# A change to a kernel

A Trainium2 kernel in Tile for eight cores. Each change is traced through the code before it is run; then its result is given, and at the end why.

## The inputs

From the reference program:

~~~python
kernel_name = 'mk_conv_preact_d2_conv_nchw256_r2_dc9fe8'
~~~

The reference program's inputs, by name, type and shape, before any split over the cores:

~~~text
x: bfloat16 [2, 128, 128, 128]
L0_conv_Wa: bfloat16 [128, 128]
L0_conv_ba: bfloat16 [128]
L0_conv_Wb: bfloat16 [128, 128]
L0_conv_bb: bfloat16 [128]
L0_conv_Wg: bfloat16 [128, 128]
L0_conv_bg: bfloat16 [128]
L0_conv_Wo: bfloat16 [128, 128]
L0_conv_bo: bfloat16 [128]
L1_conv_w_off: bfloat16 [18, 128, 3, 3]
L1_conv_b_off: bfloat16 [18]
L1_conv_w_def: bfloat16 [128, 128, 3, 3]
~~~

## The kernel

This version passes the check below. Lines that stand in the diff are not repeated here, as marked.

~~~python
from concourse import bass, mybir
from concourse.masks import make_identity
BF = mybir.dt.bfloat16
F32 = mybir.dt.float32
ACT = mybir.ActivationFunctionType
ALU = mybir.AluOpType
H = 128
W = 128
# ... lines 9 to 23 stand in the diff
    nc = tc.nc
    x = ins["x"]
    out = outs[0]
    with (
        tc.sbuf_pool(name="const", bufs=1) as const,
        tc.sbuf_pool(name="keep", bufs=1) as keep,
        tc.psum_pool(name="psum", bufs=1) as psum,
    ):
        def ps_f(name):
# ... lines 33 to 288 stand in the diff
~~~

## The check

Each version is built for the chip and then run in the instruction-level simulator with its race detector on. The run must end, and the outputs must be finite and agree with the reference within bounds. A version can fail by a data race, a semaphore race, a deadlock, NaN or inf, wrong values, a read of memory that it has not written, or a refusal by the build. The simulator fills memory that was never written with NaN and refuses most reads of bytes that still belong to an earlier tile. Tile gives a tile its slot at its first write; tiles of one tag take their slots in the order in which the code first writes them, while other ready work may be reordered; a deadlock over slots is found when the kernel is built.

## Change 1, to the kernel above

~~~diff
--- before.py
+++ after.py
@@ -9,15 +9,18 @@
 C = 128
 CL = 16
 RQ = 32
-HALO = 3
-RS = RQ + 2 * HALO
-NST = 4
-RT = RS + NST
-ZW = 3 + 132 + 3
+RS = RQ + 6
+ZW = 138
 NBX = 22
+NB = 23
+GP = 4 * NB
+GB = GP - 1
+ZPB = 10 * NB + 2
 NCLS = 24
 WIN = 120
+MTS = 153
 RAD = 2
+EPS = 1e-5
 def input_shard_spec():
     return {"x": (None, ("core_a", "core_b", "hbm"), None, None)}
 def kernel(tc, ins, outs):
@@ -33,256 +36,401 @@
             return psum.tile([128, 512], F32, name=name, tag="f", bufs=5)
         def ps_t(name):
             return psum.tile([128, 1024], BF, name=name, tag="t", bufs=3)
-        ident = const.tile([128, 128], BF, name="ident")
-        make_identity(nc, ident[:])
         stage0 = tc.sbuf_pool(name="stage0", bufs=1)
         s0 = stage0.__enter__()
         xin = s0.tile([128, 2, CL, W], BF, name="xin")
-        qs = [nc.sync, nc.scalar]
         for g in range(4):
             for b in range(2):
-                qs[b].dma_start(
+                nc.sync.dma_start(
                     out=xin[:, b, 4 * g:4 * g + 4, :],
                     in_=x[b, 4 * g:4 * g + 4, :, :].rearrange("c h w -> h c w"),
                 )
         wts = const.tile([128, 4, 128], BF, name="wts")
-        for i, n in enumerate(["Wa", "Wb", "Wg", "Wo"]):
-            nc.gpsimd.dma_start(out=wts[:, i, :], in_=ins["L0_conv_" + n][:, :])
         bias = const.tile([128, 3], BF, name="bias")
+        bbc = const.tile([128, 128], BF, name="bbc")
+        boff = const.tile([1, 18], BF, name="boff")
+        w18 = s0.tile([18, C, 9], BF, name="w18")
+        wdn = s0.tile([128, C, 9], BF, name="wdn")
+        for i, n in enumerate(["Wa", "Wg", "Wb"]):
+            nc.scalar.dma_start(out=wts[:, i, :], in_=ins["L0_conv_" + n][:, :])
         for i, n in enumerate(["ba", "bg", "bo"]):
-            nc.gpsimd.dma_start(out=bias[:, i:i + 1], in_=ins["L0_conv_" + n][:].unsqueeze(1))
-        bbc = const.tile([128, 128], BF, name="bbc")
-        nc.gpsimd.dma_start(out=bbc[:], in_=ins["L0_conv_bb"][:].partition_broadcast(128))
-        wl = tc.sbuf_pool(name="wl", bufs=1)
-        wlp = wl.__enter__()
-        w18 = wlp.tile([18, C, 9], BF, name="w18")
-        nc.gpsimd.dma_start(out=w18[:], in_=ins["L1_conv_w_off"][:, :, :, :].rearrange("j c a b -> j c (a b)"))
-        wdn = wlp.tile([128, C, 9], BF, name="wdn")
-        nc.gpsimd.dma_start(out=wdn[:], in_=ins["L1_conv_w_def"][:, :, :, :].rearrange("o c a b -> o c (a b)"))
-        boff = const.tile([1, 18], BF, name="boff")
-        nc.gpsimd.dma_start(out=boff[:], in_=ins["L1_conv_b_off"][:].unsqueeze(0))
-        z = keep.tile([128, RS, ZW], BF, name="z")
-        nc.gpsimd.memset(z[:], 0.0)
-        x1c = keep.tile([128, RQ, W], BF, name="x1c")
-        osb = keep.tile([128, RQ, W], BF, name="osb")
-        mts = [keep.tile([88, 24, 146], BF, name="mt%d" % i) for i in range(3)]
-        for t in mts:
-            nc.gpsimd.memset(t[:], 0.0)
+            nc.scalar.dma_start(out=bias[:, i:i + 1], in_=ins["L0_conv_" + n][:].unsqueeze(1))
+        nc.scalar.dma_start(out=bbc[:], in_=ins["L0_conv_bb"][:].partition_broadcast(128))
+        nc.scalar.dma_start(out=wts[:, 3, :], in_=ins["L0_conv_Wo"][:, :])
+        nc.sync.dma_start(out=w18[:], in_=ins["L1_conv_w_off"][:, :, :, :].rearrange("j c a b -> j c (a b)"))
+        nc.sync.dma_start(out=boff[:], in_=ins["L1_conv_b_off"][:].unsqueeze(0))
+        nc.sync.dma_start(out=wdn[:], in_=ins["L1_conv_w_def"][:, :, :, :].rearrange("o c a b -> o c (a b)"))
+        ident = const.tile([128, 128], BF, name="ident")
+        make_identity(nc, ident[:])
         ones = const.tile([128, 128], F32, name="ones")
         nc.vector.memset(ones[:], 1.0 / 128.0)
+        warm = const.tile([128, 1], BF, name="warm")
+        nc.vector.memset(warm[:], 0.0)
+        nc.scalar.activation(warm[:], warm[:], ACT.Sigmoid)
+        mts = [keep.tile([GB, NCLS * MTS], BF, name="mt%d" % i) for i in range(2)]
+        for t in mts:
+            nc.vector.memset(t[:], 0.0)
         e0 = const.tile([128, 128], BF, name="e0")
         nc.vector.memset(e0[:], 0.0)
         nc.vector.memset(e0[0:1, :], 1.0)
-        brow = const.tile([128, NCLS, 18], BF, name="brow")
-        nc.vector.memset(brow[:], 0.0)
-        nc.vector.tensor_copy(brow[0:1, :, :], boff[:].unsqueeze(1).to_broadcast([1, NCLS, 18]))
+        z = keep.tile([128, 40, ZW], BF, name="z")
+        zp = keep.tile([128, 24, ZPB], BF, name="zp")
+        x1c = keep.tile([128, RQ, W], BF, name="x1c")
+        osb = keep.tile([128, RQ, W], BF, name="osb")
+        x1t = s0.tile([128, 3 + 2 * H + 3, CL], BF, name="x1t")
         dcol = const.tile([128, 5], F32, name="dcol")
+        mhalf = const.tile([128, 8], F32, name="mhalf")
+        nc.gpsimd.memset(mhalf[:], -0.5)
         for d in range(5):
             nc.gpsimd.memset(dcol[:, d:d + 1], float(RAD - d))
-        mhalf = const.tile([128, 8], F32, name="mhalf")
-        nc.gpsimd.memset(mhalf[:], -0.5)
-        woff = const.tile([128, 9, 18], BF, name="woff")
-        pt = ps_t("pw")
-        for k in range(9):
-            nc.tensor.transpose(pt[:, k * 18:(k + 1) * 18], w18[:, :, 8 - k], ident[0:18, 0:18])
-        nc.vector.tensor_copy(woff[:].rearrange("c k j -> c (k j)"), pt[:, 0:162])
-        wd = const.tile([128, 9, 128], BF, name="wd")
-        for h in range(2):
-            pt = ps_t("pw")
-            n = 5 if h == 0 else 4
-            for k in range(n):
-                nc.tensor.transpose(pt[:, k * 128:(k + 1) * 128], wdn[:, :, h * 5 + k], ident[:])
-            nc.vector.tensor_copy(wd[:, h * 5:h * 5 + n, :].rearrange("c k o -> c (k o)"), pt[:, 0:n * 128])
-        x1t = s0.tile([128, 2, CL, 3 + H + 3], BF, name="x1t")
-        nc.gpsimd.memset(x1t[:, :, :, 0:3], -1.0e30)
-        nc.gpsimd.memset(x1t[:, :, :, 131:134], -1.0e30)
-        send = s0.tile([128, 8, RT, CL], BF, name="send")
-        recv = s0.tile([128, 8, RT, CL], BF, name="recv")
-        stat2 = keep.tile([128, 8, 2], F32, name="stat2")
+        nc.gpsimd.memset(x1t[:, 0:3, :], 0.0)
+        nc.gpsimd.memset(x1t[:, 259:262, :], 0.0)
+        recv = s0.tile([128, 8, RS * CL], BF, name="recv")
+        NSR = 8
+        ssend = s0.tile([128, 8, NSR, CL], BF, name="ssend")
+        srecv = s0.tile([128, 8, NSR * CL], BF, name="srecv")
+        stat1 = const.tile([128, 8, 2], F32, name="stat1")
+        stat2 = const.tile([128, 8, 2], F32, name="stat2")
+        sc1 = const.tile([128, 2, 8], F32, name="sc1")
+        sc2 = const.tile([128, 2, 8], F32, name="sc2")
         with tc.sbuf_pool(name="l0", bufs=2) as l0:
-            def combine(mv, n, eps):
-                st = l0.tile([128, n, 2], F32, name="st%d" % n)
-                nc.vector.tensor_copy(st[:, :, 0:1], mv[:, :, 0:1])
-                nc.vector.tensor_tensor(st[:, :, 1:2], mv[:, :, 0:1], mv[:, :, 0:1], op=ALU.mult)
-                nc.vector.tensor_tensor(st[:, :, 1:2], st[:, :, 1:2], mv[:, :, 1:2], op=ALU.add)
+            def combine(mv, u0, n, sc, negmean):
+                me, va = mv[:, u0:u0 + n, 0], mv[:, u0:u0 + n, 1]
+                sq = l0.tile([128, 8], F32, name="sq")
+                nc.vector.tensor_tensor(sq[:, 0:n], me, me, op=ALU.mult)
+                nc.vector.tensor_tensor(va, sq[:, 0:n], va, op=ALU.add)
                 ps = ps_f("pst")
-                nc.tensor.matmul(ps[:, 0:2 * n], lhsT=ones[:], rhs=st[:].rearrange("p n s -> p (n s)"), start=True, stop=True)
-                gm = l0.tile([128, n, 2], F32, name="gm%d" % n)
-                nc.vector.tensor_copy(gm[:].rearrange("p n s -> p (n s)"), ps[:, 0:2 * n])
-                sc = l0.tile([128, n, 3], F32, name="sc%d" % n)
-                nc.vector.tensor_tensor(sc[:, :, 2:3], gm[:, :, 0:1], gm[:, :, 0:1], op=ALU.mult)
-                nc.vector.tensor_tensor(sc[:, :, 2:3], gm[:, :, 1:2], sc[:, :, 2:3], op=ALU.subtract)
-                nc.vector.tensor_scalar(sc[:, :, 2:3], sc[:, :, 2:3], 0.0, eps, op0=ALU.max, op1=ALU.add)
-                nc.gpsimd.tensor_tensor(sc[:, :, 0], sc[:, :, 2], mhalf[:, 0:n], op=ALU.pow)
-                nc.vector.scalar_tensor_tensor(sc[:, :, 1:2], gm[:, :, 0:1], -1.0, sc[:, :, 0:1], op0=ALU.mult, op1=ALU.mult)
-                return sc
-            for g in range(4):
-                mv = l0.tile([128, 2, 2], F32, name="mv")
+                nc.tensor.matmul(ps[:, 0:2 * n], lhsT=ones[:], rhs=mv[:, u0:u0 + n, :].rearrange("p n s -> p (n s)"), start=True, stop=True)
+                gm = l0.tile([128, 16], F32, name="gm")
+                nc.vector.tensor_copy(gm[:, 0:2 * n], ps[:, 0:2 * n])
+                gv = gm[:, 0:2 * n].rearrange("p (n s) -> p n s", s=2)
+                nc.vector.scalar_tensor_tensor(sq[:, 0:n], gv[:, :, 0], -1.0, gv[:, :, 0], op0=ALU.mult, op1=ALU.mult)
+                nc.vector.scalar_tensor_tensor(sq[:, 0:n], sq[:, 0:n], EPS, gv[:, :, 1], op0=ALU.add, op1=ALU.add)
+                nc.vector.tensor_scalar(sq[:, 0:n], sq[:, 0:n], EPS, None, op0=ALU.max)
+                nc.gpsimd.tensor_tensor(sc[:, 0, u0:u0 + n], sq[:, 0:n], mhalf[:, 0:n], op=ALU.pow)
+                if negmean:
+                    nc.vector.tensor_scalar(sc[:, 1, u0:u0 + n], gv[:, :, 0], -1.0, None, op0=ALU.mult)
+                else:
+                    nc.vector.scalar_tensor_tensor(
+                        sc[:, 1, u0:u0 + n], gv[:, :, 0], -1.0, sc[:, 0, u0:u0 + n], op0=ALU.mult, op1=ALU.mult)
+            def xu(u):
+                return xin[:, u % 2, 4 * (u // 2):4 * (u // 2) + 4, :]
+            def stats1(u):
+                bs = l0.tile([128, 6], F32, name="bs")
+                nc.vector.bn_stats(bs[:], xu(u).rearrange("p c w -> p (c w)"))
+                nc.vector.bn_aggr(stat1[:, u, :], bs[:])
+            live = {}
+            def stage_a(u):
+                ptr = ps_t("ptr")
+                for j in range(4):
+                    nc.tensor.transpose(ptr[:, j * 128:(j + 1) * 128], xu(u)[:, j, :], ident[:])
+                pT = l0.tile([128, 512], BF, name="pT")
+                nc.vector.tensor_scalar(pT[:], ptr[:, 0:512], sc1[:, 0, u:u + 1], sc1[:, 1, u:u + 1], op0=ALU.mult, op1=ALU.add)
+                live[u] = [pT]
+            def stage_b(u):
+                pT, = live[u]
+                pa = ps_f("pa")
+                nc.tensor.matmul(pa[:], lhsT=wts[:, 0, :], rhs=pT[:], start=True, stop=True)
+                pb = ps_f("pb")
+                for j in range(4):
+                    nc.tensor.matmul(pb[:, j * 128:(j + 1) * 128], lhsT=pT[:, j * 128:(j + 1) * 128], rhs=wts[:, 2, :], start=True, stop=True)
+                pg = ps_f("pg")
+                nc.tensor.matmul(pg[:], lhsT=wts[:, 1, :], rhs=pT[:], start=True, stop=True)
+                aT = l0.tile([128, 512], BF, name="aT")
+                nc.scalar.activation(aT[:], pa[:], ACT.Identity, bias=bias[:, 0:1])
+                bm = l0.tile([128, 4, 128], BF, name="bm")
+                pbv = pb[:].rearrange("p (c l) -> p c l", c=4)
+                if u % 2:
+                    nc.scalar.activation(bm[:], pbv, ACT.Copy)
+                else:
+                    nc.vector.tensor_copy(bm[:], pbv)
+                gT = l0.tile([128, 512], BF, name="gT")
+                nc.scalar.activation(gT[:], pg[:], ACT.Sigmoid, bias=bias[:, 1:2])
+                live[u] = [aT, bm, gT]
+            def stage_c(u):
+                aT, bm, gT = live[u]
+                pab = ps_f("pab")
+                nc.tensor.matmul(pab[:], lhsT=bbc[:], rhs=aT[:], start=True, stop=False)
+                for j in range(4):
+                    nc.tensor.matmul(pab[:, j * 128:(j + 1) * 128], lhsT=bm[:, j, :], rhs=aT[:, j * 128:(j + 1) * 128], start=False, stop=(j == 3))
+                m = l0.tile([128, 512], BF, name="m")
+                nc.vector.tensor_tensor(m[:], pab[:], gT[:], op=ALU.mult)
+                live[u] = [m]
+            def stage_d(u):
+                m, = live.pop(u)
+                b, g = u % 2, u // 2
+                po = ps_f("po")
+                nc.tensor.matmul(po[:], lhsT=wts[:, 3, :], rhs=m[:], start=True, stop=False)
+                for j in range(4):
+                    nc.tensor.matmul(po[:, j * 128:(j + 1) * 128], lhsT=xu(u)[:, j, :], rhs=ident[:], start=False, stop=(j == 3))
+                nc.scalar.activation(
+                    x1t[:, 3 + 128 * b:131 + 128 * b, 4 * g:4 * g + 4].rearrange("p h c -> p c h"),
+                    po[:].rearrange("p (c h) -> p c h", c=4), ACT.Identity, bias=bias[:, 2:3])
+                bs2 = l0.tile([128, 6], F32, name="bs2")
+                nc.vector.bn_stats(bs2[:], po[:])
+                nc.vector.bn_aggr(stat2[:, u, :], bs2[:])
+                nc.vector.tensor_tensor(stat2[:, u, 0:1], stat2[:, u, 0:1], bias[:, 2:3], op=ALU.add)
+            for t in range(11):
+                if t == 0:
+                    stats1(0)
+                    stats1(1)
+                    combine(stat1, 0, 2, sc1, False)
+                if t == 1:
+                    for u in range(2, 8):
+                        stats1(u)
+                    combine(stat1, 2, 6, sc1, False)
+                if t >= 2 and t - 2 < 8:
+                    stage_c(t - 2)
+                if t < 8:
+                    stage_a(t)
+                if t >= 1 and t - 1 < 8:
+                    stage_b(t - 1)
+                if t >= 3:
+                    stage_d(t - 3)
+                if t == 8:
+                    combine(stat2, 0, 6, sc2, True)
+            with tc.collective(replica_groups=[list(range(8))], shared_outs=[recv[:], srecv[:]], sems=2) as cc:
+                xs = x1t[:, 0:38, :]
+                src = bass.AP(tensor=xs.tensor, offset=xs.offset, ap=[list(xs.ap[0]), [32 * CL, 8], [1, RS * CL]])
+                inc0 = cc.remote_dma_broadcast_einops(recv[:], src, remote_sem=cc.sems[0], rearrange="R p S f -> S p R f")
+                combine(stat2, 6, 2, sc2, True)
+                nc.gpsimd.memset(ssend[:], 0.0)
                 for b in range(2):
-                    bs = l0.tile([128, 6], F32, name="bs")
-                    nc.vector.bn_stats(bs[:], xin[:, b, 4 * g:4 * g + 4, :].rearrange("p c w -> p (c w)"))
-                    nc.vector.bn_aggr(mv[:, b, :], bs[:])
-                sc = combine(mv, 2, 1e-5)
-                for b in range(2):
-                    ptr = ps_t("ptr")
-                    for j in range(4):
-                        nc.tensor.transpose(ptr[:, j * 128:(j + 1) * 128], xin[:, b, 4 * g + j, :], ident[:])
-                    pT = l0.tile([128, 512], BF, name="pT")
-                    nc.vector.tensor_scalar(pT[:], ptr[:, 0:512], sc[:, b, 0:1], sc[:, b, 1:2], op0=ALU.mult, op1=ALU.add)
-                    pa = ps_f("pa")
-                    nc.tensor.matmul(pa[:], lhsT=wts[:, 0, :], rhs=pT[:], start=True, stop=True)
-                    pb = ps_f("pb")
-                    for j in range(4):
-                        nc.tensor.matmul(pb[:, j * 128:(j + 1) * 128], lhsT=pT[:, j * 128:(j + 1) * 128], rhs=wts[:, 1, :], start=True, stop=True)
-                    pg = ps_f("pg")
-                    nc.tensor.matmul(pg[:], lhsT=wts[:, 2, :], rhs=pT[:], start=True, stop=True)
-                    aT = l0.tile([128, 512], BF, name="aT")
-                    nc.scalar.activation(aT[:], pa[:], ACT.Identity, bias=bias[:, 0:1])
-                    bm = l0.tile([128, 4, 128], BF, name="bm")
-                    nc.vector.tensor_tensor(bm[:], pb[:].rearrange("p (c l) -> p c l", c=4), bbc[:].unsqueeze(1).to_broadcast([128, 4, 128]), op=ALU.add)
-                    gT = l0.tile([128, 512], BF, name="gT")
-                    nc.scalar.activation(gT[:], pg[:], ACT.Sigmoid, bias=bias[:, 1:2])
-                    pab = ps_f("pab")
-                    for j in range(4):
-                        nc.tensor.matmul(pab[:, j * 128:(j + 1) * 128], lhsT=bm[:, j, :], rhs=aT[:, j * 128:(j + 1) * 128], start=True, stop=True)
-                    m = l0.tile([128, 512], BF, name="m")
-                    nc.vector.tensor_tensor(m[:], pab[:], gT[:], op=ALU.mult)
-                    po = ps_f("po")
-                    nc.tensor.matmul(po[:], lhsT=wts[:, 3, :], rhs=m[:], start=True, stop=False)
-                    for j in range(4):
-                        nc.tensor.matmul(po[:, j * 128:(j + 1) * 128], lhsT=xin[:, b, 4 * g + j, :], rhs=ident[:], start=False, stop=(j == 3))
-                    nc.scalar.activation(
-                        x1t[:, b, 4 * g:4 * g + 4, 3:131], po[:].rearrange("p (c h) -> p c h", c=4), ACT.Identity, bias=bias[:, 2:3]
-                    )
-                    bs2 = l0.tile([128, 6], F32, name="bs2")
-                    xs = l0.tile([128, 512], BF, name="xs")
-                    nc.vector.tensor_copy(xs[:].rearrange("p (c h) -> p c h", c=4), x1t[:, b, 4 * g:4 * g + 4, 3:131])
-                    nc.vector.bn_stats(bs2[:], xs[:])
-                    nc.vector.bn_aggr(stat2[:, b * 4 + g, :], bs2[:])
-                    for q in range(4):
-                        nc.gpsimd.tensor_copy(
-                            send[:, b * 4 + q, 0:RS, 4 * g:4 * g + 4],
-                            x1t[:, b, 4 * g:4 * g + 4, 32 * q:32 * q + RS].rearrange("p c h -> p h c"),
-                        )
-            sc2 = combine(stat2, 8, 1e-5)
-            for s in range(2):
-                full = l0.tile([128, 2, 4, 4], F32, name="full")
-                hi = l0.tile([128, 2, 4, 4], BF, name="hi")
-                lo = l0.tile([128, 2, 4, 4], BF, name="lo")
-                nc.vector.tensor_copy(
-                    full[:].rearrange("p b g j -> p (b g) j"), sc2[:, :, s:s + 1].to_broadcast([128, 8, 4]))
-                nc.vector.tensor_copy(hi[:], full[:])
-                nc.vector.tensor_tensor(lo[:], full[:], hi[:], op=ALU.subtract)
-                for b in range(2):
-                    for r, t in ((RS + 2 * s, hi), (RS + 2 * s + 1, lo)):
-                        nc.vector.tensor_copy(
-                            send[:, b * 4:b * 4 + 4, r, :],
-                            t[:, b, :, :].rearrange("p g j -> p (g j)").unsqueeze(1).to_broadcast([128, 4, 16]),
-                        )
-        with tc.collective(replica_groups=[list(range(8))], shared_outs=[recv[:]], sems=1) as cc:
-            inc = cc.remote_dma_broadcast_einops(
-                recv[:].rearrange("p r h c -> p r (h c)"), send[:].rearrange("p r h c -> p r (h c)"),
-                remote_sem=cc.sems[0], rearrange="R p S f -> S p R f")
-            cc.wait_inc(cc.sems[0], inc, acquire=[recv[:]])
-        rowt = s0.tile([128, RT, C], BF, name="rowt")
-        for h0, h1 in ((RS, RT), (0, 8), (8, 16), (16, 24), (24, 32), (32, RS)):
+                    nc.gpsimd.memset(ssend[:, 4 * b, 4, :], -1.0e30)
+                    nc.gpsimd.memset(ssend[:, 4 * b + 3, 6, :], -1.0e30)
+                for s in range(2):
+                    full = sc2[:, s, :].rearrange("p (g b) -> p b g", b=2)
+                    hi = l0.tile([128, 2, 4], BF, name="hi")
+                    lo = l0.tile([128, 2, 4], BF, name="lo")
+                    nc.vector.tensor_copy(hi[:], full)
+                    nc.vector.tensor_tensor(lo[:], full, hi[:], op=ALU.subtract)
+                    for i, t in enumerate((hi, lo)):
+                        for b in range(2):
+                            tv = t[:, b, :].unsqueeze(1).unsqueeze(3)
+                            for row, q0, q1 in (((i, 0, 4),) if s == 0 else ((2 + i, 0, 4), (4 + i, 1, 4), (6 + i, 0, 3))):
+                                n = q1 - q0
+                                nc.vector.tensor_copy(
+                                    ssend[:, 4 * b + q0:4 * b + q1, row, :].rearrange("p q (g j) -> p q g j", j=4),
+                                    tv.to_broadcast([128, n, 4, 4]))
+                inc1 = cc.remote_dma_broadcast_einops(
+                    srecv[:], ssend[:].rearrange("p r h c -> p r (h c)"), remote_sem=cc.sems[1], rearrange="R p S f -> S p R f")
+                woff0 = l0.tile([128, 9, 18], BF, name="woff0", bufs=1)
+                pt = ps_t("pw")
+                for k in range(9):
+                    nc.tensor.transpose(pt[:, k * 18:(k + 1) * 18], w18[:, :, 8 - k], ident[0:18, 0:18])
+                nc.vector.tensor_copy(woff0[:].rearrange("c k j -> c (k j)"), pt[:, 0:162])
+                wd0 = l0.tile([128, 9, 128], BF, name="wd0", bufs=1)
+                for h in range(2):
+                    pt = ps_t("pw")
+                    n = 5 if h == 0 else 4
+                    for k in range(n):
+                        nc.tensor.transpose(pt[:, k * 128:(k + 1) * 128], wdn[:, :, h * 5 + k], ident[:])
+                    nc.vector.tensor_copy(wd0[:, h * 5:h * 5 + n, :].rearrange("c k o -> c (k o)"), pt[:, 0:n * 128])
+                brow = const.tile([128, NCLS, 18], BF, name="brow")
+                nc.gpsimd.memset(brow[:], 0.0)
+                nc.gpsimd.tensor_copy(brow[0:1, :, :], boff[:].unsqueeze(1).to_broadcast([1, NCLS, 18]))
+                nc.gpsimd.memset(z[:, :, 0:3], 0.0)
+                nc.gpsimd.memset(z[:, :, 131:ZW], 0.0)
+                nc.gpsimd.memset(z[:, RS:40, 3:131], 0.0)
+                nc.gpsimd.memset(zp[:, :, 9 * NB:ZPB], 0.0)
+                cc.wait_inc(cc.sems[0], inc0, acquire=[recv[:]])
+                cc.wait_inc(cc.sems[1], inc1, acquire=[srecv[:]])
+            rowt = s0.tile([128, RS, C], BF, name="rowt")
+            rv = recv[:].rearrange("p s (h c) -> p h s c", c=CL)
+            groups = [(0, 8), (8, 16), (16, 24), (24, 32), (32, RS)]
+            for h0, h1 in groups:
+                nc.vector.tensor_copy(rowt[:, h0:h1, :].rearrange("p h (s c) -> p h s c", s=8), rv[:, h0:h1, :, :])
+            srow = s0.tile([128, NSR, C], BF, name="srow")
             nc.vector.tensor_copy(
-                rowt[:, h0:h1, :].rearrange("p h (s c) -> p h s c", s=8), recv[:, :, h0:h1, :].rearrange("p s h c -> p h s c"))
-        rows = rowt[:]
-        pst = ps_f("pst2")
-        for s in range(2):
-            for t in range(2):
-                nc.tensor.matmul(pst[:, s:s + 1], lhsT=rows[:, RS + 2 * s + t, :], rhs=e0[:, 0:1], start=(t == 0), stop=(t == 1))
-        cst = const.tile([128, 2], F32, name="cst")
-        nc.vector.tensor_copy(cst[:], pst[:, 0:2])
-        for r0 in range(0, RS, 8):
-            n = min(8, RS - r0)
-            ptr = ps_t("pz")
-            for r in range(n):
-                nc.tensor.transpose(ptr[:, r * 128:(r + 1) * 128], rows[:, r0 + r, :], ident[:])
-            pv = ptr[:, 0:n * 128].rearrange("p (r w) -> p r w", r=n)
-            nc.scalar.activation(z[:, r0:r0 + n, 3:131], pv, ACT.Relu, scale=cst[:, 0:1], bias=cst[:, 1:2])
-            a, bnd = max(r0, 3), min(r0 + n, 35)
-            nc.vector.tensor_copy(x1c[:, a - 3:bnd - 3, :], pv[:, a - r0:bnd - r0, :])
-        wl.__exit__(None, None, None)
+                srow[:].rearrange("p h (s c) -> p h s c", s=8), srecv[:].rearrange("p s (h c) -> p h s c", c=CL))
+            pst = ps_f("pst2")
+            for s in range(4):
+                for t in range(2):
+                    nc.tensor.matmul(pst[:, s:s + 1], lhsT=srow[:, 2 * s + t, :], rhs=e0[:, 0:1], start=(t == 0), stop=(t == 1))
+            cst = const.tile([128, 4], F32, name="cst")
+            nc.vector.tensor_copy(cst[:], pst[:, 0:4])
+            woff = const.tile([128, 9, 18], BF, name="woff")
+            nc.vector.tensor_scalar(woff[:], woff0[:], cst[:, 0:1], None, op0=ALU.mult)
+            wd = const.tile([128, 9, 128], BF, name="wd")
+            nc.vector.tensor_scalar(wd[:], wd0[:], cst[:, 0:1], None, op0=ALU.mult)
+            for gi, (r0, r1) in enumerate(groups):
+                n = r1 - r0
+                ptr = ps_t("pz")
+                for r in range(n):
+                    nc.tensor.transpose(ptr[:, r * 128:(r + 1) * 128], rowt[:, r0 + r, :], ident[:])
+                pv = ptr[:, 0:n * 128].rearrange("p (r w) -> p r w", r=n)
+                for a, e, col in ((r0, min(r1, 3), 2), (max(r0, 3), min(r1, 35), 1), (max(r0, 35), r1, 3)):
+                    if a >= e:
+                        continue
+                    dst, src = z[:, a:e, 3:131], pv[:, a - r0:e - r0, :]
+                    if gi % 2:
+                        nc.scalar.activation(dst, src, ACT.Relu, bias=cst[:, col:col + 1])
+                    else:
+                        nc.vector.tensor_scalar(dst, src, cst[:, col:col + 1], 0.0, op0=ALU.add, op1=ALU.max)
+                a, e = max(r0, 3), min(r1, 35)
+                if gi % 2:
+                    nc.vector.tensor_copy(x1c[:, a - 3:e - 3, :], pv[:, a - r0:e - r0, :])
+                else:
+                    nc.scalar.activation(x1c[:, a - 3:e - 3, :], pv[:, a - r0:e - r0, :], ACT.Copy)
         stage0.__exit__(None, None, None)
         with tc.sbuf_pool(name="l1", bufs=2) as l1:
-            msb = [l1.tile([WIN, 216, 88], BF, name="msb%d" % i, bufs=1) for i in range(2)]
-            zw = l1.tile([128, 176, WIN], BF, name="zw", bufs=1)
-            for by in range(8):
-                src0 = z[:, 4 * by:4 * by + 10, 0:12]
-                sap = [list(d) for d in src0.ap]
-                src = bass.AP(tensor=src0.tensor, offset=src0.offset, ap=[sap[0], [6, NBX], [ZW, 10], [1, 12]])
-                nc.vector.tensor_copy(zw[:, by * NBX:(by + 1) * NBX, :].rearrange("p b (s t) -> p b s t", s=10), src)
-            for G in range(2):
+            msb = [l1.tile([WIN, 216, GP], BF, name="msb%d" % i, bufs=1) for i in range(2)]
+            zt = z[:, 0:1, 0:1]
+            def zview(row, ap):
+                return bass.AP(tensor=zt.tensor, offset=zt.offset + row, ap=[list(zt.ap[0])] + ap)
+            def phase_copy(G):
+                for i, yph in enumerate((2, 3, 0, 1)):
+                    if G == 0:
+                        b0, b1 = (0, 5) if yph >= 2 else (1, 5)
+                    else:
+                        b0, b1 = 5, 9
+                    n = b1 - b0
+                    dst = zp[:, yph * 6:yph * 6 + 6, b0 * NB:b1 * NB].rearrange("p x (y j) -> p x y j", j=NB)
+                    src = zview((4 * b0 + yph) * ZW, [[1, 6], [4 * ZW, n], [6, NB]])
+                    if G == 0:
+                        if i % 2:
+                            nc.vector.tensor_copy(dst, src)
+                        else:
+                            nc.scalar.activation(dst, src, ACT.Copy)
+                    else:
+                        nc.gpsimd.tensor_copy(dst, src)
+            hats = [None, None]
+            def offsets(G):
                 po = ps_f("poff")
-                nc.tensor.matmul(po[0:88, 0:432], lhsT=e0[:, 0:88], rhs=brow[:].rearrange("p c j -> p (c j)"), start=True, stop=False)
-                pv = po[0:88, 0:432].rearrange("p (y x j) -> p y x j", y=4, x=6)
+                nc.tensor.matmul(po[0:GB, 0:432], lhsT=e0[:, 0:GB], rhs=brow[:].rearrange("p c j -> p (c j)"), start=True, stop=False)
+                pv = po[0:GB, 0:432].rearrange("p (y x j) -> p y x j", y=4, x=6)
                 for ry in range(-1, 5):
                     for rx in range(-1, 7):
                         y0, y1 = max(ry - 1, 0), min(ry + 1, 3) + 1
                         x0, x1 = max(rx - 1, 0), min(rx + 1, 5) + 1
                         wv = woff[:].rearrange("c (a b) j -> c a b j", a=3)[:, y0 - ry + 1:y1 - ry + 1, x0 - rx + 1:x1 - rx + 1, :]
-                        lhs = zw[:, 88 * G:88 * G + 88, (HALO + ry) * 12 + HALO + rx]
+                        sy, sx = 3 + ry, 3 + rx
+                        st = (4 * G + sy // 4) * NB + sx // 6
+                        lhs = zp[:, (sy % 4) * 6 + sx % 6, st:st + GB]
                         nc.tensor.matmul(pv[:, y0:y1, x0:x1, :], lhsT=lhs, rhs=wv, start=False, stop=(ry == 4 and rx == 6))
-                tt = l1.tile([88, 5, 432], F32, name="tt", tag="S")
+                tt = l1.tile([GB, 5, 432], F32, name="tt", bufs=1)
+                hat = l1.tile([GB, 5, NCLS, 9, 2], BF, name="hat")
+                hv = hat[:].rearrange("p d c k a -> p d (c k a)")
                 for d in range(5):
-                    nc.scalar.activation(tt[:, d, :], po[0:88, 0:432], ACT.Abs, bias=dcol[0:88, d:d + 1])
-                hat = l1.tile([88, 5, 24, 9, 2], BF, name="hat", bufs=1)
-                nc.vector.tensor_scalar(hat[:].rearrange("p d c k a -> p (d c k a)"), tt[:].rearrange("p d n -> p (d n)"), 1.0, -1.0, op0=ALU.min, op1=ALU.add)
+                    nc.scalar.activation(tt[:, d, :], po[0:GB, 0:432], ACT.Abs, bias=dcol[0:GB, d:d + 1])
+                    nc.vector.tensor_scalar(hv[:, d, :], tt[:, d, :], 1.0, -1.0, op0=ALU.min, op1=ALU.add)
+                hats[G] = hat
+            def products(G, k, eng):
+                hat = hats[G]
+                mt = mts[k % 2]
+                hv = hat[:, :, :, k, :].rearrange("p d c a -> p c d a")
+                hy = hv[:, :, :, 0:1].to_broadcast([GB, NCLS, 5, 5])
+                hx = hv[:, :, :, 1].unsqueeze(2).to_broadcast([GB, NCLS, 5, 5])
+                d0 = mt[:, 26:27]
+                o = bass.AP(tensor=d0.tensor, offset=d0.offset, ap=[list(d0.ap[0]), [MTS, NCLS], [12, 5], [1, 5]])
+                eng.tensor_tensor(o, hy, hx, op=ALU.mult)
+            def mt_group(G, k, h, eng):
+                ky, kx = k // 3, k % 3
+                off = (2 - ky) * 12 + 2 - kx
+                mt = mts[k % 2]
+                ptr = ps_t("pm")
+                for i in range(8):
+                    c = 8 * h + i
+                    st = 26 + c * MTS - ((c // 6 + 2) * 12 + c % 6 + 2) + off
+                    nc.tensor.transpose(ptr[0:WIN, i * GP:i * GP + GB], mt[:, st:st + WIN], ident[0:GB, 0:GB])
+                c0 = k * NCLS + 8 * h
+                dst = msb[G][:, c0:c0 + 8, 0:GB]
+                src = ptr[0:WIN, 0:8 * GP].rearrange("p (c b) -> p c b", c=8)[:, :, 0:GB]
+                if eng == "a":
+                    nc.scalar.activation(dst, src, ACT.Copy)
+                else:
+                    nc.vector.tensor_copy(dst, src)
+            zws, xws = {}, {}
+            def window(by, eng):
+                zw = l1.tile([128, NBX, WIN], BF, name="zw")
+                eng.tensor_copy(zw[:].rearrange("p b (s t) -> p b s t", s=10),
+                                zview(4 * by * ZW, [[6, NBX], [ZW, 10], [1, 12]]))
+                zws[by] = zw
+                xws[by] = l1.tile([WIN, NBX, 128], BF, name="xw")
+            def xw_group(by, b0, eng):
+                n = min(8, NBX - b0)
+                ptr = ps_t("px")
+                for i in range(n):
+                    nc.tensor.transpose(ptr[0:WIN, i * 128:(i + 1) * 128], zws[by][:, b0 + i, :], ident[:])
+                dst, src = xws[by][:, b0:b0 + n, :].rearrange("p b c -> p (b c)"), ptr[0:WIN, 0:n * 128]
+                if eng == "a":
+                    nc.scalar.activation(dst, src, ACT.Copy)
+                else:
+                    nc.vector.tensor_copy(dst, src)
+            Ss = {}
+            def samp(by, bx, eng):
+                G, byl = by // 4, by % 4
+                if bx == 0:
+                    Ss[by] = l1.tile([128, 36, 132], BF, name="S")
+                sp = ps_f("sp")
+                for i in range(2):
+                    nc.tensor.matmul(sp[:, i * 216:(i + 1) * 216], lhsT=xws[by][:, bx + i, :],
+                                     rhs=msb[G][:, :, byl * NB + bx + i], start=True, stop=True)
+                src = sp[:, 0:432].rearrange("p (i m x) -> p m i x", i=2, x=6)
+                dst = Ss[by][:, :, 6 * bx:6 * bx + 12].rearrange("p m (i x) -> p m i x", i=2)
+                if eng == "a":
+                    nc.scalar.activation(dst, src, ACT.Copy)
+                else:
+                    nc.vector.tensor_copy(dst, src)
+            def wdef(by):
+                pw = ps_f("pwd")
                 for k in range(9):
-                    ky, kx = k // 3, k % 3
-                    mt = mts[k % 3]
-                    for y in range(4):
-                        hv = hat[:, :, 6 * y:6 * y + 6, k, :].rearrange("p d x a -> p x d a")
-                        hy = hv[:, :, :, 0:1].to_broadcast([88, 6, 5, 5])
-                        hx = hv[:, :, :, 1].unsqueeze(2).to_broadcast([88, 6, 5, 5])
-                        p0 = (y + 2) * 12 + 2
-                        dst = mt[:, 6 * y, p0:p0 + 1]
-                        o = bass.AP(tensor=dst.tensor, offset=dst.offset, ap=[list(dst.ap[0]), [147, 6], [12, 5], [1, 5]])
-                        nc.vector.tensor_tensor(o, hy, hx, op=ALU.mult)
-                    off = (2 - ky) * 12 + 2 - kx
+                    nc.tensor.matmul(pw[:], lhsT=wd[:, k, :], rhs=Ss[by][:, 4 * k:4 * k + 4, 0:128], start=(k == 0), stop=(k == 8))
+                nc.vector.tensor_tensor(
+                    osb[:, 4 * by:4 * by + 4, :], pw[:].rearrange("p (y x) -> p y x", y=4), x1c[:, 4 * by:4 * by + 4, :], op=ALU.add)
+            stg = [tc.dram_tile([8, 128, 4 * W], BF, name="stg%d" % i) for i in range(8)]
+            with tc.collective(replica_groups=[list(range(8))], shared_outs=[s[:, :, :] for s in stg], sems=8) as cc:
+                incs = {}
+                def send(by):
+                    incs[by] = cc.remote_dma_broadcast_einops(
+                        stg[by][:, :, :], osb[:, 4 * by:4 * by + 4, :].rearrange("p r w -> p (r w)"),
+                        remote_sem=cc.sems[by], repeat="R p f -> S R p f")
+                def store(by):
+                    cc.wait_inc(cc.sems[by], incs[by], acquire=[stg[by][:, :, :]])
+                    for b in range(2):
+                        [nc.sync, nc.sync][b].dma_start(
+                            out=out[b, :, :, :].rearrange("o (q r) w -> q o r w", q=4)[:, :, 4 * by:4 * by + 4, :].rearrange("q o r w -> q o (r w)"),
+                            in_=stg[by][4 * b:4 * b + 4, :, :])
+                phase_copy(0)
+                window(0, nc.vector)
+                offsets(0)
+                phase_copy(1)
+                window(1, nc.vector)
+                for by in range(2):
+                    for j, b0 in enumerate((0, 8, 16)):
+                        xw_group(by, b0, "a" if j % 2 else "v")
+                offsets(1)
+                for k in range(9):
+                    products(0, k, nc.gpsimd if k % 3 == 2 else nc.vector)
                     for h in range(3):
-                        ptr = ps_t("pm")
-                        for i in range(8):
-                            nc.tensor.transpose(ptr[0:WIN, i * 88:(i + 1) * 88], mt[:, 8 * h + i, off:off + WIN], ident[0:88, 0:88])
-                        c0 = k * 24 + 8 * h
-                        nc.vector.tensor_copy(msb[G][:, c0:c0 + 8, :].rearrange("p c b -> p (c b)"), ptr[0:WIN, 0:704])
-                for byl in range(4):
-                    by = 4 * G + byl
-                    S = l1.tile([128, 36, 132], BF, name="S", tag="S")
-                    xw = l1.tile([WIN, NBX, 128], BF, name="xw")
-                    for b0 in range(0, NBX, 8):
-                        n = min(8, NBX - b0)
-                        ptr = ps_t("px")
-                        for i in range(n):
-                            bx = b0 + i
-                            nc.tensor.transpose(ptr[0:WIN, i * 128:(i + 1) * 128], zw[:, by * NBX + bx, :], ident[:])
-                        nc.scalar.activation(xw[:, b0:b0 + n, :].rearrange("p b c -> p (b c)"), ptr[0:WIN, 0:n * 128], ACT.Copy)
-                    for bx in range(0, NBX, 2):
-                        sp = ps_f("sp")
-                        for i in range(2):
-                            bi = byl * NBX + bx + i
-                            nc.tensor.matmul(sp[:, i * 216:(i + 1) * 216], lhsT=xw[:, bx + i, :], rhs=msb[G][:, :, bi], start=True, stop=True)
-                        for i in range(2):
-                            src = sp[:, i * 216:(i + 1) * 216].rearrange("p (m x) -> p m x", x=6)
-                            dst = S[:, :, 6 * (bx + i):6 * (bx + i) + 6]
-                            if i == 0:
-                                nc.scalar.activation(dst, src, ACT.Copy)
-                            else:
-                                nc.vector.tensor_copy(dst, src)
-                    pw = ps_f("pwd")
-                    for k in range(9):
-                        nc.tensor.matmul(pw[:], lhsT=wd[:, k, :], rhs=S[:, 4 * k:4 * k + 4, 0:128], start=(k == 0), stop=(k == 8))
-                    nc.vector.tensor_tensor(
-                        osb[:, 4 * by:4 * by + 4, :], pw[:].rearrange("p (y x) -> p y x", y=4), x1c[:, 4 * by:4 * by + 4, :], op=ALU.add)
-        with tc.sbuf_pool(name="gat", bufs=1) as gat:
-            every = gat.tile([128, 8, RQ * W], BF, name="every")
-            with tc.collective(replica_groups=[list(range(8))], shared_outs=[every[:]], sems=1) as cc:
-                inc = cc.remote_dma_broadcast_einops(
-                    every[:], osb[:].rearrange("p r w -> p (r w)"), remote_sem=cc.sems[0], repeat="R p f -> S p R f")
-                cc.wait_inc(cc.sems[0], inc, acquire=[every[:]])
-            for b in range(2):
-                qs[b].dma_start(
-                    out=out[b, :, :, :].rearrange("c h w -> c (h w)"),
-                    in_=every[:, 4 * b:4 * b + 4, :].rearrange("p q f -> p (q f)"))
+                        mt_group(0, k, h, "a" if h == 2 else "v")
+                fill = []
+                for by in range(8):
+                    if by < 4:
+                        for k in ([0, 1, 2], [3, 4], [5, 6], [7, 8])[by]:
+                            fill += [lambda k=k: products(1, k, nc.gpsimd)]
+                            fill += [lambda k=k, h=h: mt_group(1, k, h, "v") for h in range(3)]
+                    nfill = len(fill)
+                    fill += []
+                    if by + 2 < 8:
+                        window_at, xg = by + 2, [(by + 2, b0) for b0 in (0, 8, 16)]
+                    else:
+                        xg = []
+                    n = NBX // 2
+                    done = 0
+                    for i in range(n):
+                        samp(by, 2 * i, "a" if by < 4 or i % 2 == 0 else "v")
+                        want = (i + 1) * nfill // n
+                        while done < want:
+                            fill[done]()
+                            done += 1
+                    fill = []
+                    wdef(by)
+                    send(by)
+                    if xg:
+                        window(by + 2, nc.vector)
+                        for j, (a, b0) in enumerate(xg):
+                            xw_group(a, b0, "v")
+                    if by >= 1:
+                        store(by - 1)
+                store(7)
~~~

### Trace

1. Diff, in order.
   - Constants: `NB = 23`, `GP = 92`, `GB = 91`, `ZPB = 232`, `MTS = 153`.
   - Loads: weights move from the gpsimd queue to scalar and sync, with `wts` order Wa, Wg, Wb, Wo.
   - Tiles: two `mts` of [91, 3672], a 40-row `z`, a new `zp`, `x1t` as [w, 262, 16], and `recv`, `ssend`, `srecv`, `stat1`, `sc1`, `sc2`.
   - Layer 0 becomes stages a to d over t = 0..10. Tag "f" keeps 5 banks and tag "t" keeps 3.
   - The first collective has two sends on two semaphores. The norm scale moves into `woff` and `wd`.
   - Layer 1 gains `phase_copy`, flat `products`, 91-column transposes and `fill`. The second collective lands in eight DRAM `stg` tiles with eight semaphores.

2. Loads. `xin` was already filled as BF by the sync and scalar queues. The Trainium skill's DMA page ties casting to GpSimd, so `x` is bf16 in DRAM. Could the weights be fp32 and now need a cast? The input listing gives them all as bfloat16. `x` and `out` both move as BF on HWDGE too, so no load needs a cast. Indices: `pa` uses 0 (Wa), `pg` 1 (Wg), `pb` 2 (Wb), `po` 3 (Wo), all matching.

3. Layer 0 slots. `pT` of u is written at t = u and read at t = u+1, after `stage_a(u+1)` writes a second one: two live, `bufs=2`. `aT`, `bm`, `gT` are read by `stage_c(u)` before `stage_b(u+1)` writes. `m` of u is read by `stage_d(u)` after `stage_c(u+1)`: two live. At most `pa`, `pb`, `pg` are open together in "f". No first write waits on a reader that comes later in the code.

4. Accumulation in `pab`. The `bbc` matmul starts over all 512 columns, then four `start=False` matmuls add. It contributes bb[l] times the column sum of `aT`, which equals the old bias inside `bm`. In `po`, `Wo` starts and four identity matmuls add. Groups in a bank do not interleave.

5. Statistics. `combine` forms var + mean², averages with 1/128, then E − mean² + EPS, floored at EPS. Does `combine(stat2, 0, 6, ...)` read unwritten entries? At t = 8 `stage_d(5)` is called first, so u = 0..5 exist; u = 6, 7 come at t = 9, 10 before the second call. `stat2` is taken from `po` without its bias, and the mean is corrected by `bias[:, 2:3]`.

6. First send. The hand-made source ends at 7·512 + 608 = 4192 = 262·16 elements, exactly the row of `x1t`. Rows 0..2 and 259..261 are memset, the rest written by `stage_d`. Rank 3's lower halo holds batch 1 rows. Does this give wrong borders? `ssend` row 6 for q = 3 and row 4 for q = 0 are −1e30, their low halves stay 0, and the copies use q ranges 1..4 and 0..3. The relu then gives 0 in `z` rows 0..2 or 35..37. Closed.

7. Folding. u = 2g + b, and `"p (g b) -> p b g"` matches. `z` = relu(x − mean), with positive rstd multiplied into `woff` and `wd` on partition c. This equals relu of the normalized value. `srow` columns give pst 0..3: scale, −mean, top, bottom.

8. `z` coverage: columns 0..2 and 131..137 memset, rows 38..39 memset, rows 0..37 by the five groups. `window(7)` reads rows 28..37 and columns up to 126 + 11 = 137. `phase_copy` reads up to row 4·8 + 3 = 35 and column 5 + 132 = 137. All written.

9. `zp` reads. For G = 0, sy = 2..7: phases 2 and 3 start at 0, phases 0 and 1 only at 23 or later. The greatest index is 23 + 1 + 90 = 114, under 5·23 = 115. Does phase 0 block 0, never written, get read? sy = 4 gives sy//4 = 1, so st is at least 23: no. For G = 1 the greatest is 115 + 1 + 90 = 206, under 9·23 = 207. Phases 2 and 3 start at 92, written by the first copy. Partition 22 of each 23 is a finite spare.

10. `mts`. Class c lies at B = 26 + 153c through B + 52. The window starts at B − p0 + off. First: c = 0, off = 0 gives 0. A middle case: c = 8 has p0 = 40. Last: c = 23, p0 = 67, off = 26 gives 3504, ending at 3624 of 3672. The previous class ends at B − 101 while a window starts no earlier than B − 67; the next begins at B + 153 while a window ends by B + 119. In-window position p0 − off is as before. Every k rewrites the same cells, so the zeros remain.

11. Odd transposes. 91 bf16 outputs at i·92: the Trainium skill's PSUM page says the unpaired last slot zeroes the following half-word. Does it hit data? Starts are even, the half-word is column 91 of the group, and the next group begins at 92. The copy takes `0:GB`. `samp` reads at most 3·23 + 21 = 90. The spare is never consumed.

12. Sampling. `sp` holds 2·216 = 432 columns as (i m x). `S` receives 6·bx..6·bx+12, ending at 132 for bx = 20. `window(by+2)` follows the last `samp(by)`, so `zw`, `xw` and `S` with two slots each rotate freely. `products(1, k)` always precedes its three `mt_group` calls. By = 0..3 finish all nine k before `samp(4)` reads `msb[1]`.

13. Operands. GpSimd takes only SBUF products, copies and memsets. PSUM evacuations run on ScalarE and VectorE. PSUM is 5 + 3 = 8 banks. Layer 1 needs about 137.6 KB, with keep 53.2 KB and const about 6 KB: about 197 KB against 213 KB usable, so ample.

14. Output. `send(by)` and `store(by)` use `cc.sems[by]`, one send each, so no wait can be met by another increment. `store(by-1)` is issued after `send(by)`, on every core alike. `stg[by]` is [R, p, f], matching `"R p f -> S R p f"`. The store reads it after `wait_inc(... acquire=...)`. The slice `4 * by:4 * by + 4` of each q reaches all 32 rows after eight trips. Later `wdef` calls write other `osb` rows than the one being sent.

15. Weighing: no place produced a fault. The riskiest new access is the shifted 91-wide `zp` read, closed by `b0, b1 = (0, 5) if yph >= 2 else (1, 5)` with indices 114 and 206. What remains is builder acceptance of the DRAM collective and the HWDGE weight loads, which no printed line contradicts. The forecast is a pass.

Verdict before the run: it passes the check (chance of passing: 80 in 100).

### Result

The version passed the check.

## Why change 1 passed

A near version read memory that it had not written, or went out of bounds:

~~~text
concourse.bass_interp.WorkerFailure: Worker process crashed during simulation: 1 (exit code 1), 2 (exit code 1), 3 (exit code 1), 4 (exit code 1), 5 (exit code 1), 6 (exit code 1), 7 (exit code 1), 8 (exit code 1)
Worker 1 raised RuntimeError: Attempt to read data for sbuf tensor zp_150 (id: 20) accessed memory that's partially uninitialized
(The other workers' errors are in this exception's `raised`, and on stderr.)
~~~

From that version to this one:

~~~diff
--- before.py
+++ after.py
@@ -14,5 +14,6 @@
 NBX = 22
 NB = 23
-GB = 4 * NB
+GP = 4 * NB
+GB = GP - 1
 ZPB = 10 * NB + 2
 NCLS = 24
@@ -274,5 +275,5 @@
         stage0.__exit__(None, None, None)
         with tc.sbuf_pool(name="l1", bufs=2) as l1:
-            msb = [l1.tile([WIN, 216, GB], BF, name="msb%d" % i, bufs=1) for i in range(2)]
+            msb = [l1.tile([WIN, 216, GP], BF, name="msb%d" % i, bufs=1) for i in range(2)]
             zt = z[:, 0:1, 0:1]
             def zview(row, ap):
@@ -332,7 +333,8 @@
                     c = 8 * h + i
                     st = 26 + c * MTS - ((c // 6 + 2) * 12 + c % 6 + 2) + off
-                    nc.tensor.transpose(ptr[0:WIN, i * GB:(i + 1) * GB], mt[:, st:st + WIN], ident[0:GB, 0:GB])
+                    nc.tensor.transpose(ptr[0:WIN, i * GP:i * GP + GB], mt[:, st:st + WIN], ident[0:GB, 0:GB])
                 c0 = k * NCLS + 8 * h
-                dst, src = msb[G][:, c0:c0 + 8, :].rearrange("p c b -> p (c b)"), ptr[0:WIN, 0:8 * GB]
+                dst = msb[G][:, c0:c0 + 8, 0:GB]
+                src = ptr[0:WIN, 0:8 * GP].rearrange("p (c b) -> p c b", c=8)[:, :, 0:GB]
                 if eng == "a":
                     nc.scalar.activation(dst, src, ACT.Copy)
~~~

The easiest place to break is the stationary read in `offsets(0)`, `zp[:, (sy % 4) * 6 + sx % 6, st:st + GB]`. For G = 0, sy runs 2 to 7 and sx 2 to 9, so st is at most 23 + 1 = 24. `phase_copy(0)` fills blocks up to `b1 = 5`, columns through 5·23 − 1 = 114; block 5 comes only from `phase_copy(1)`, which the code writes after `offsets(0)`. With `GB = GP - 1` = 91 the last column read is 24 + 90 = 114, the last one filled.

The near version has `GB = 4 * NB` = 92, so the same slice ends at 115. That column belongs to block 5 and is still unwritten, which fits the message's "sbuf tensor zp_150" being "partially uninitialized". The message does not name the instruction, but only `offsets` reads `zp`, so the reader is `offsets(0)`. G = 1 would not do it: there 116 + 91 = 207, and `nc.gpsimd.memset(zp[:, :, 9 * NB:ZPB], 0.0)` covers columns from 207.

The deciding rule, that a matmul's read of never-written memory is refused, comes from the check and the message; the counts come from the code. The lost column 91 is not needed, since `samp` reads at most 3·23 + 21 = 90.

The trace in hindsight. The forecast was right. Step 9 decided it: it took the greatest G = 0 index, 114, against the filled 115 columns, which is the exact margin the near version lost. One slip in that step: "Partition 22 of each 23 is a finite spare" holds for three groups only; the spares are 22, 45 and 68, because 91 partitions end at 90. Step 13 says that GpSimd takes only products, copies and memsets, but it also runs the `op=ALU.pow` in `combine`; all its operands are in SBUF, so nothing breaks. The other counts recompute. The pass shows that the builder and simulator accept the weight loads of step 2 on the scalar and sync queues, and also the collective into the DRAM `stg` tiles left open in step 15. The chip itself was not run.

To carry over. When a tile is filled in two parts with the first consumer between them, compare the last index of the widest shifted read with the last index the first part fills, at the largest shift.
